# A change to a kernel

A Trainium2 kernel in raw Bass. Each change is traced through the code before it is run; then its result is given, and at the end why.

## The inputs

From the reference program:

~~~python
kernel_name = 'mk_xattn_ffn_d4_seqx_r4_e9e46a'
~~~

The reference program's inputs, by name, type and shape:

~~~text
x: float32 [16, 112, 256]
ctx_1024: float32 [16, 375, 256]
mask_BxS_ik0: int32 [16, 112]
mask_1xSxS2_ff0: float32 [1, 112, 375]
L0_xattn_wq: float32 [256, 256]
L0_xattn_wk: float32 [256, 256]
L0_xattn_wv: float32 [256, 256]
L0_xattn_wo: float32 [256, 256]
L0_xattn_bq: float32 [256]
L0_xattn_bk: float32 [256]
L0_xattn_bv: float32 [256]
L0_xattn_bo: float32 [256]
L0_ffn_Wg: float32 [256, 8]
L0_ffn_W1: float32 [8, 256, 1024]
L0_ffn_b1: float32 [8, 1024]
L0_ffn_W2: float32 [8, 1024, 256]
L0_ffn_b2: float32 [8, 256]
L1_xattn_kernel_q: float32 [1, 1, 256, 256]
L1_xattn_kernel_k: float32 [1, 1, 256, 256]
L1_xattn_kernel_v: float32 [1, 1, 256, 256]
L1_xattn_bias_q: float32 [256]
L1_xattn_bias_k: float32 [256]
L1_xattn_bias_v: float32 [256]
L1_ffn_ln1_g: float32 [256]
L1_ffn_ln1_b: float32 [256]
L1_ffn_Wqkv: float32 [256, 768]
L1_ffn_Wproj: float32 [256, 256]
L1_ffn_ln2_g: float32 [256]
L1_ffn_ln2_b: float32 [256]
L1_ffn_Wgate: float32 [256, 8]
L1_ffn_W1: float32 [8, 256, 1024]
L1_ffn_b1: float32 [8, 1024]
L1_ffn_W2: float32 [8, 1024, 256]
L1_ffn_b2: float32 [8, 256]
L2_xattn_Wq: float32 [256, 1024]
L2_xattn_Wk: float32 [256, 1024]
L2_xattn_Wv: float32 [256, 1024]
L2_xattn_Wo: float32 [1024, 256]
L2_ffn_w_gate: float32 [256, 8]
L2_ffn_b_gate: float32 [8]
L2_ffn_W1: float32 [8, 256, 1024]
L2_ffn_b1: float32 [8, 1024]
L2_ffn_W2: float32 [8, 1024, 256]
L2_ffn_b2: float32 [8, 256]
L3_xattn_W_Query: float32 [256, 1024]
L3_xattn_W_Key: float32 [256, 1024]
L3_xattn_W_Value: float32 [256, 1024]
L3_xattn_W_Output: float32 [1024, 256]
L3_xattn_B_Query: float32 [1024]
L3_xattn_B_Key: float32 [1024]
L3_xattn_B_Value: float32 [1024]
L3_xattn_B_Output: float32 [256]
L3_ffn_router_w: float32 [16, 256]
L3_ffn_router_bias: float32 [16]
L3_ffn_up_proj: float32 [16, 256, 128]
L3_ffn_gate_proj: float32 [16, 256, 128]
L3_ffn_down_proj: float32 [16, 128, 256]
L3_ffn_sh_gate: float32 [256, 256]
L3_ffn_sh_up: float32 [256, 256]
L3_ffn_sh_down: float32 [256, 256]
~~~

## The kernel

This version passes the check below. Parts that the changes do not touch are left out, as marked.

~~~python
from contextlib import ExitStack
import concourse.bass as bass
from concourse import mybir
F32 = mybir.dt.float32
I32 = mybir.dt.int32
U32 = mybir.dt.uint32
BF16 = mybir.dt.bfloat16
F32R = mybir.dt.float32r
ALU = mybir.AluOpType
ACT = mybir.ActivationFunctionType
AX = mybir.AxisListType.X
B, T, D = 16, 112, 256
S, SJ, J = 375, 125, 3
SP = 376
P = 128
DC = D // P
H = 16
# ... lines 18 to 23 left out
        self.sem, self.start = sem, start
    def at(self, n):
        return n + self.start
    def stage_over(self, n):
        self.start += n
class Batch:
    def __init__(self, i, k):
        self.n = 2 * i + k
        self.half = i + k // 2
        self.par = k % 2
        self.i, self.k = i, k
    def __add__(self, d):
        return Batch(self.i, self.k + d)
def before(b, h, d):
    return (b, h - d) if h >= d else (b + -1, h - d + H)
class Core:
    def __init__(self, nc, ctx):
        self.nc, self.ctx, self.counters = nc, ctx, {}
        self.held, self.times_held = {}, 0
        self.bank = [ctx.enter_context(nc.psum_tensor(f"bank{i}", [P, HALF], F32)) for i in range(8)]
    def keep(self, name, shape, dt=F32):
        return self.ctx.enter_context(self.nc.sbuf_tensor(name, shape, dt))
    def counter(self, name):
        if name not in self.counters:
            start = 0 if name in BY_POOL_DMA else CREDIT
            self.counters[name] = Counter(self.ctx.enter_context(self.nc.semaphore(name)), start)
        return self.counters[name]
# ... lines 51 to 81 left out
def cross_attention(nc, core, name, ctx_in, w, dh, mask=None):
    E = H * dh
    EC = E // P
    NQ = -(-EC // 4)
    VW = min(E, HALF)
    NV = J * E // VW
    NOT = -(-EC // 4)
    NY = 2 if EC > 2 else 1
    YW = D // NY
    G = min(H, HALF // dh)
    NG = H // G
    scale = float(dh) ** -0.5
# ... lines 94 to 102 stand in the diff
    first_pieces = ["L0", "L1", "Q0", "Q1", "K0", "K1", "K2", "K3", "K4", "K5", "K6", "K7",
                    "V0", "V1", "V2", "V3", "V4", "V5"]
    every = [p for ps in order.values() for p in ps]
    first_pieces = [p for p in first_pieces if p in every]
    per_batch = {"L": 2, "Q": NQ, "K": EC, "V": NV, "O": NOT, "Y": NY}
    ctx = ExitStack()
    with ctx:
        def sb(n, shape, dt=F32):
            return ctx.enter_context(nc.sbuf_tensor(f"{name}_{n}", shape, dt))
        if wide:
            wq, wo, v = core.held["wq"], core.held["wo"], (core.held["v0"], core.held["v1"])
            wk, wv = v[0][:, 0:DC, :], v[1][:, 0:DC, :]
            wk_hi, wk_lo, wv_hi, wv_lo = (sb(n, [P, DC, E], F32R) for n in ("wk_hi", "wk_lo", "wv_hi", "wv_lo"))
            ctxT = sb("ctxT", [P, DC, SP])
            ctx_hi = [sb(f"ctx_hi{i}", [P, DC, SP], F32R) for i in range(2)]
# ... lines 118 to 129 stand in the diff
            v = [sb(f"v{i}", [P, J, E]) for i in range(2)]
            ctxT = [sb(f"ctxT{i}", [P, DC, S]) for i in range(2)]
            q = [sb(f"q{i}", [P, H, T]) for i in range(2)]
            kT = [sb(f"kT{i}", [P, EC, S]) for i in range(2)]
# ... lines 134 to 136 left out
        probs = [sb(f"probs{i}", [T, S]) for i in range(2)]
        probsT = [sb(f"probsT{i}", [SJ, J, T]) for i in range(2)]
        negmax = [sb(f"negmax{i}", [T, H]) for i in range(2)]
        sums = [sb(f"sums{i}", [T, H]) for i in range(2)]
        inverse = sb("inverse", [T, H])
        o = sb("o", [T, E])
        oT = sb("oT", [P, EC, T])
        if biased:
            bq, bk, bv = (sb(n, [P, EC]) for n in ("bq", "bk", "bv"))
            bo = sb("bo", [1, D])
        if mask:
# ... lines 148 to 151 left out
            keys = sb("keys", [T, S])
            headmask = sb("headmask", [P, P // dh])
            barred = [sb(f"barred{i}", [T, S], BF16) for i in range(2)]
            barred_ready = core.counter("barred_ready")
        weights = core.counter("weights")
        ctx_here = [core.counter(f"ctx_here{i}") for i in range(2)]
# ... lines 158 to 160 left out
        scored = core.counter("scored")
        maxed = core.counter("maxed")
        exped = core.counter("exped")
        turned = core.counter("turned")
        probsT_ready = core.counter("probsT_ready")
        pv_done = core.counter("pv_done")
        o_ready = core.counter("o_ready")
# ... lines 168 to 172 left out
        psS, psT, psO, ring = core.bank[0:2], core.bank[2:4], core.bank[4:6], core.bank[6:8]
# ... lines 174 to 176 left out
        def pieces_at(h, b_first, b_last):
            for p in order.get(h, []):
                if p[0] in "OY":
                    if not b_first:
# ... lines 181 to 183 left out
        def slots(b_first):
# ... lines 185 to 188 left out
            for h in range(H):
                for p, d in pieces_at(h, b_first, False):
# ... lines 191 to 211 left out
        def run(heads, first, last, tail, engine):
            first(Batch(0, 0))
            heads(Batch(0, 0), True, False)
            with engine.Fori(0, (B - 4) // 2) as i:
# ... lines 216 to 221 left out
        with nc.Block() as block:
            @block.sync
            def _(sp):
                if not wide:
# ... lines 226 to 235 left out
                def load(b):
                    sp.dma_start(ctxT[b.par][:, :, :], ctx_in[bass.ds(b.n, 1)].rearrange("a p c s -> p (a c) s"))\
                        .then_inc(ctx_here[b.par].sem, 16)
                if wide:
# ... lines 240 to 250 stand in the diff
                with sp.Fori(0, (B - 2) // 2) as i:
                    for k in (2, 3):
                        b = Batch(i, k)
                        sp.wait_ge(made["V"].sem, made["V"].at(count("V%d" % (NV - 1), b + -2)))
# ... lines 255 to 257 left out
            def _(pe):
                def piece(p, b, slot):
# ... lines 260 to 267 left out
                    elif p[0] == "Q":
                        pe.wait_ge(taken["L"].sem, taken["L"].at(count("L1", b)))
                        cs = range(4 * m, min(4 * m + 4, EC))
# ... lines 271 to 275 left out
                    elif p[0] == "K" and wide:
                        pe.wait_ge(ctx_split.sem, ctx_split.at(b.n + 1))
                        for n, (wt, c) in enumerate(((wk_hi, ctx_hi), (wk_hi, ctx_lo), (wk_lo, ctx_hi))):
                            for k in range(DC):
                                ins = pe.matmul(bank[:, 0:SP], wt[:, k, m * P:(m + 1) * P], c[b.par][:, k, :],
                                                start=(n + k == 0), stop=(n + k == DC + 1))
                    elif p[0] == "V" and wide:
                        pe.wait_ge(ctx_split.sem, ctx_split.at(b.n + 1))
                        j, vn = m // (E // VW), m % (E // VW)
                        for n, (wt, c) in enumerate(((wv_hi, ctx_hi), (wv_lo, ctx_hi), (wv_hi, ctx_lo))):
                            for k in range(DC):
                                ins = pe.matmul(bank[0:SJ, 0:VW], c[b.par][:, k, j * SJ:(j + 1) * SJ],
                                                wt[:, k, vn * VW:(vn + 1) * VW],
                                                start=(n + k == 0), stop=(n + k == DC + 1))
                    elif p[0] == "K":
                        pe.wait_ge(ctx_here[b.par].sem, ctx_here[b.par].at(16 * b.half + 16))
                        for k in range(DC):
                            ins = pe.matmul(bank[:, 0:S], wk[:, k, m * P:(m + 1) * P], ctxT[b.par][:, k, :],
                                            start=(k == 0), stop=(k == DC - 1))
                    elif p[0] == "V":
                        pe.wait_ge(ctx_here[b.par].sem, ctx_here[b.par].at(16 * b.half + 16))
                        j, n = m // (E // VW), m % (E // VW)
                        for k in range(DC):
# ... lines 299 to 305 stand in the diff
                                               o[:, c * P:(c + 1) * P], core.ident[0:T, 0:T])
                    else:
                        pe.wait_ge(taken["O"].sem, taken["O"].at(count("O%d" % (NOT - 1), b)))
                        for c in range(EC):
                            ins = pe.matmul(bank[0:T, 0:YW], oT[:, c, :], wo[:, c, m * YW:(m + 1) * YW],
                                            start=(c == 0), stop=(c == EC - 1 and not biased))
                        if biased:
                            ins = pe.matmul(bank[0:T, 0:YW], core.ones[0:1, 0:T], bo[0:1, m * YW:(m + 1) * YW],
                                            start=False, stop=True)
                    ins.then_inc(made[p[0]].sem, 1)
                def scores(b, h):
# ... lines 317 to 329 stand in the diff
                        pe.wait_ge(taken["K"].sem, taken["K"].at(EC * b.n + EC))
                        pe.wait_ge(barred_ready.sem, barred_ready.at(b.n + 1))
                    pe.matmul(psS[h % 2][0:T, 0:S], core.ident_b[0:T, 0:T], barred[b.par][:, :],
                              start=True, stop=False)
                    pe.matmul(psS[h % 2][0:T, 0:S], q[b.par][:, h, :], kT[b.par][:, h * dh // P, :],
                              start=False, stop=True).then_inc(scored.sem, 1)
                def turn(b, h):
                    pe.wait_ge(exped.sem, exped.at(H * b.n + h + 1))
                    for j in range(J):
                        ins = pe.transpose(psT[h % 2][0:SJ, j * T:(j + 1) * T],
                                           probs[h % 2][:, j * SJ:(j + 1) * SJ], core.ident[0:T, 0:T])
                    ins.then_inc(turned.sem, 1)
                def values(b, h):
                    pe.wait_ge(probsT_ready.sem, probsT_ready.at(H * b.n + h + 1))
                    if h == 0:
                        pe.wait_ge(taken["V"].sem, taken["V"].at(NV * b.n + NV))
                    if h % G == 0:
                        pe.wait_ge(o_ready.sem, o_ready.at(NG * b.n + h // G - 1))
                    bank = psO[(b.par * NG + h // G) % 2]
                    for j in range(J):
                        ins = pe.matmul(bank[0:T, h % G * dh:(h % G + 1) * dh], probsT[h % 2][:, j, :],
                                        v[b.par][0:SJ, j, h * dh:(h + 1) * dh], start=(j == 0), stop=(j == J - 1))
                    ins.then_inc(pv_done.sem, 1)
                def heads(b, b_first, b_last, split_next=True):
                    where = slots(b_first)
                    for h in range(H):
                        scores(b, h)
                        if not (b_first and h < 1):
                            turn(*before(b, h, 1))
                        if not (b_first and h < 2):
                            values(*before(b, h, 2))
                        for p, d in pieces_at(h, b_first, b_last):
                            at, (prior, pd) = where[p] if not b_last else last_where[p]
                            piece(p, b + d, (at, (prior, b + pd)))
                def first(b):
                    where = first_slots()
                    for p in first_pieces:
                        if wide and p in ("K0", "V0"):
                            pe.wait_ge(w_split.sem, w_split.at("KV".index(p[0]) + 1))
                        at, prior = where[p]
                        piece(p, b, (at, prior and (prior[0], b)))
                def tail(b):
                    turn(b, H - 1)
                    values(b, H - 2)
                    values(b, H - 1)
# ... lines 375 to 383 left out
                if mask:
                    pe.wait_ge(setup_done.sem, setup_done.at(1))
                    pe.matmul(psS[0][0:T, 0:B], upto[:, :], stepsf[:, :], start=True, stop=True)\
# ... lines 387 to 390 left out
            def _(act):
                act.preload_act_table(ACT.Exp)
                act.wait_ge(weights.sem, weights.at(16 * nweights))
                def take(p, b, at):
# ... lines 395 to 398 left out
                    if p[0] == "L":
                        ins = act.activation(hT[:, m, :], bank[:, 0:T], ACT.Copy)
                    elif p[0] == "K" and wide:
                        for i in range(2):
                            rows = slice(i * dh, (i + 1) * dh)
                            ins = act.activation(keys_hl[b.par][rows, 2 * m + i, :], bank[rows, 0:SP], ACT.Identity,
                                                 bias=bk[rows, m:m + 1] if biased else 0.0)
                        ins.then_inc(k_high.sem, 1)
                        return
                    elif p[0] == "K":
                        if biased:
                            ins = act.activation(kT[b.par][:, m, :], bank[:, 0:S], ACT.Identity, bias=bk[:, m:m + 1])
                        else:
                            ins = act.activation(kT[b.par][:, m, :], bank[:, 0:S], ACT.Copy)
                    elif p[0] == "V":
                        j, n = m // (E // VW), m % (E // VW)
                        ins = act.activation(v[b.par][0:SJ, j, n * VW:(n + 1) * VW], bank[0:SJ, 0:VW], ACT.Copy)
                    else:
                        cs = range(4 * m, min(4 * m + 4, EC))
                        if biased:
                            for c in cs:
                                ins = act.activation(oT[:, c, :], bank[:, (c - 4 * m) * T:(c - 4 * m + 1) * T],
                                                     ACT.Identity, bias=bv[:, c:c + 1])
                        else:
# ... lines 423 to 432 stand in the diff
                                       accum_out=sums[b.par][:, h:h + 1]).then_inc(exped.sem, 1)
                        for p, d in pieces_at(h, b_first, b_last):
                            take(p, b + d, where[p][0] if not b_last else tails.index(p) % 2)
                def first(b):
                    where = first_slots()
# ... lines 438 to 443 stand in the diff
                run(heads, first, None, tail, act)
            @block.gpsimd
            def _(pool):
                def rstd(b):
# ... lines 448 to 451 left out
                with pool.Fori(0, B - 1) as i:
# ... lines 453 to 456 left out
            def _(dve):
                def x_of(b):
                    return core.x[:, bass.ds(b.n, 1), :].rearrange("t a d -> t (a d)")
# ... lines 460 to 469 left out
                def bar(b):
                    dve.tensor_scalar(barred[b.par][:, :], keys[:, :], last_key[:, bass.ds(b.n, 1)], NEG,
                                      ALU.is_gt, ALU.mult).then_inc(barred_ready.sem, 1)
                def take(p, b, at):
                    bank, m = ring[at], int(p[1])
                    if p[0] not in ("YQK" if wide else "YQ"):
                        return
                    if p[0] == "K":
                        dve.wait_ge(k_high.sem, k_high.at(count(p, b)))
                        for i in range(2):
                            rows, other = slice(i * dh, (i + 1) * dh), slice((1 - i) * dh, (2 - i) * dh)
                            ins = dve.scalar_tensor_tensor(
                                out=keys_hl[b.par][other, 2 * m + i, :], in0=bank[rows, 0:SP],
                                scalar=bk[rows, m:m + 1] if biased else 0.0,
                                in1=keys_hl[b.par][rows, 2 * m + i, :].bitcast(F32), op0=ALU.add, op1=ALU.subtract)
# ... lines 485 to 487 left out
                    if p[0] == "Y":
                        xb = core.x[:, bass.ds(b.n, 1), m * YW:(m + 1) * YW].rearrange("t a d -> t (a d)")
                        ins = dve.tensor_tensor(xb, bank[0:T, 0:YW], xb, ALU.add)
                    elif EC > 2:
                        cs = range(4 * m, min(4 * m + 4, EC))
# ... lines 493 to 501 left out
                    else:
                        HC = P // dh
                        for c in range(EC):
# ... lines 505 to 510 left out
                def split_ctx(b):
                    dve.wait_ge(ctx_here[0].sem, ctx_here[0].at(16 * b.n + 16))
                    dve.tensor_copy(ctx_hi[b.par][:, :, :], ctxT[:, :, :])
                    dve.drain()
                    dve.tensor_tensor(ctx_lo[b.par][:, :, :], ctxT[:, :, :], ctx_hi[b.par][:, :, :].bitcast(F32),
                                      ALU.subtract).then_inc(ctx_split.sem, 1)
# ... lines 517 to 531 stand in the diff
                    dve.wait_ge(scored.sem, scored.at(H * b.n + h + 1))
                    dve.tensor_reduce(negmax[b.par][:, h:h + 1], psS[h % 2][0:T, 0:S], AX, ALU.max,
                                      negate=True).then_inc(maxed.sem, 1)
                def take_probsT(b, h):
                    dve.wait_ge(turned.sem, turned.at(H * b.n + h + 1))
                    dve.tensor_copy(probsT[h % 2][:, :, :],
                                    psT[h % 2][0:SJ, 0:J * T].rearrange("p (j t) -> p j t", t=T))\
                        .then_inc(probsT_ready.sem, 1)
                def divide(b, g):
                    dve.wait_ge(pv_done.sem, pv_done.at(H * b.n + (g + 1) * G))
                    dve.reciprocal(inverse[:, g * G:(g + 1) * G], sums[b.par][:, g * G:(g + 1) * G])
                    dve.drain()
                    bank = psO[(b.par * NG + g) % 2]
                    dve.tensor_tensor(o[:, g * G * dh:(g + 1) * G * dh].rearrange("t (h e) -> t h e", e=dh),
                                      bank[0:T, 0:G * dh].rearrange("t (h e) -> t h e", e=dh),
                                      inverse[:, g * G:(g + 1) * G].unsqueeze(2).broadcast_to([T, G, dh]),
                                      ALU.mult).then_inc(o_ready.sem, 1)
                def heads(b, b_first, b_last, split_next=True):
                    where = slots(b_first)
# ... lines 551 to 557 stand in the diff
                        if h == 3 and not b_first:
                            divide(b + -1, NG - 1)
                        if h == 4 and not b_last:
                            normalise_end(b + 1)
                        if h == 6 and mask and not b_last:
                            bar(b + 1)
                        if wide and not b_last and h in (12, 14):
                            low_queries(b + 1, (h - 12) // 2)
                            dve.drain()
                        if NG == 2 and h == 11:
                            divide(b, 0)
                        for p, d in pieces_at(h, b_first, b_last):
                            take(p, b + d, where[p][0] if not b_last else tails.index(p) % 2)
                        if wide and not b_last:
# ... lines 572 to 575 left out
                def first(b):
                    if wide:
# ... lines 578 to 583 left out
                    where = first_slots()
                    for p in first_pieces:
                        take(p, b, where[p][0])
                        if wide and p[0] == "Q":
                            high_queries(b, int(p[1]))
# ... lines 589 to 595 stand in the diff
                        take(p, b, where[p][0])
                dve.wait_ge(weights.sem, weights.at(16 * nweights))
                if wide:
                    for whole, low, high in ((wk, wk_lo, wk_hi), (wv, wv_lo, wv_hi)):
                        dve.tensor_copy(high[:, :, :], whole)
                        dve.drain()
                        dve.tensor_tensor(low[:, :, :], whole, high[:, :, :].bitcast(F32), ALU.subtract)\
                            .then_inc(w_split.sem, 1)
                    dve.memset(ctxT[:, :, S:SP], 0.0)
                    dve.drain()
                if biased and EC > 2:
                    dve.tensor_scalar(bq[:, :], bq[:, :], scale, None, ALU.mult)
                if mask:
                    dve.tensor_copy(stepsf[:, :], steps[:, :]).then_inc(setup_done.sem, 1)
                    dve.wait_ge(cums.sem, cums.at(1))
                    dve.tensor_copy(last_key[:, :], psS[0][0:T, 0:B]).then_inc(setup_done.sem, 1)
                dve.drain()
                run(heads, first, None, tail, dve)
        weights.stage_over(16 * nweights)
        if wide:
            ctx_here[0].stage_over(16 * B)
            w_split.stage_over(2)
# ... lines 618 to 623 stand in the diff
        for s in (var_ready, rstd_ready, normed_ready):
            s.stage_over(B)
        for s in (scored, maxed, exped, turned, probsT_ready, pv_done):
            s.stage_over(B * H)
        o_ready.stage_over(B * NG)
        if mask:
            barred_ready.stage_over(B)
# ... lines 631 to 641 left out
def batch_row(t, b):
    return t[:, bass.ds(b.n, 1), :].rearrange("t a d -> t (a d)")
def pair_loop(engine, body, n):
    with engine.Fori(0, n // 2) as i:
        body(Batch(i, 0))
        body(Batch(i, 1))
def route(nc, core, name, w, E, topk, how, tile):
# ... lines 649 to 656 left out
    with ctx:
        def sb(n, shape, dt=F32):
            return ctx.enter_context(nc.sbuf_tensor(f"{name}_route_{n}", shape, dt))
# ... lines 660 to 691 left out
        slots_ready = core.counter("o_ready")
# ... lines 693 to 709 left out
        with nc.Block() as block:
            @block.sync
            def _(sp):
                for dst, s in loads:
                    sp.dma_start(dst[tuple([slice(None)] * len(dst.shape))], s).then_inc(weights.sem, 16)
# ... lines 715 to 753 left out
            def _(act):
                act.preload_act_table(ACT.Exp)
                def body(b):
                    act.wait_ge(made_L.sem, made_L.at(b.n + 1))
                    src_ = psL[b.par][:, 0:DC * T].rearrange("p (k t) -> p k t", t=T)
                    act.activation(hT[b.par][:, :, :], src_, ACT.Copy).then_inc(taken_L.sem, 1)
                    if tile:
                        act.activation(batch_row(core.held["h_all"], b), normed[b.par][:, :], ACT.Copy).then_inc(kept_copy.sem, 1)
                    else:
                        act.activation(core.held["hT_all"][:, :, bass.ds(b.n * T, T)], src_, ACT.Copy).then_inc(kept_copy.sem, 1)
# ... lines 764 to 910 left out
def expert_tiles(nc, core, name, w, tile, NT, func, dynamic):
# ... lines 912 to 915 left out
    with ctx:
        def sb(n, shape, dt=F32):
            return ctx.enter_context(nc.sbuf_tensor(f"{name}_{n}", shape, dt))
# ... lines 919 to 935 left out
        def rows(dram, t):
            return dram[bass.ds(t.n * tile, tile), :].rearrange("(c p) d -> p c d", p=CW)
        with nc.Block() as block:
            @block.sync
            def _(sp):
                def store(t):
                    sp.dma_start(rows(slots_out, t), ys[t.par][:, :, :]).then_inc(stored[t.par].sem, 16)
                def load(t, wait):
                    if wait:
                        sp.wait_ge(xT_made.sem, xT_made.at(t.n - 1))
                    sp.dma_start(xs[t.par][:, :, :], rows(slots_in, t)).then_inc(x_here[t.par].sem, 16)
# ... lines 947 to 1014 left out
            def _(act):
                act.preload_act_table(func)
                def take_xT(t):
                    act.wait_ge(xT_made.sem, xT_made.at(t.n + 1))
                    act.activation(xT[:, 0, :], psX[0][:, 0:tile], ACT.Copy)
                    act.activation(xT[:, 1, :], psX[1][:, 0:tile], ACT.Copy).then_inc(xT_taken.sem, 1)
# ... lines 1021 to 1050 left out
def combine(nc, core, name, topk, next_loads=()):
# ... lines 1052 to 1085 left out
def dense_experts(nc, core, name, w, NE):
    GT, GB = 4 * T, 4
    NG = B // GB
    ctx = ExitStack()
    with ctx:
        def sb(n, shape, dt=F32):
            return ctx.enter_context(nc.sbuf_tensor(f"{name}_{n}", shape, dt))
# ... lines 1093 to 1103 left out
        with nc.Block() as block:
# ... lines 1105 to 1120 left out
            def _(pe):
# ... lines 1122 to 1136 left out
                def down(e, g):
                    pe.wait_ge(u_taken.sem, u_taken.at(NG * e.n + (g + 1)))
# ... lines 1139 to 1150 left out
            def _(act):
                act.preload_act_table(ACT.Silu)
                def body(e):
                    for g in range(NG):
                        act.wait_ge(g_made.sem, g_made.at(NG * e.n + (g + 1)))
                        act.wait_ge(u_taken.sem, u_taken.at(NG * e.n + (g - 1)))
# ... lines 1157 to 1159 left out
            def _(dve):
                def mix(e, g):
                    dve.wait_ge(g_taken.sem, g_taken.at(NG * e.n + (g + 1)))
                    dve.wait_ge(u_made.sem, u_made.at(NG * e.n + (g + 1)))
# ... lines 1164 to 1188 left out
def relu_attention(nc, core, name, ctx_in, w):
    scale = float(D) ** -0.5
    ctx = ExitStack()
    with ctx:
        def sb(n, shape, dt=F32):
            return ctx.enter_context(nc.sbuf_tensor(f"{name}_{n}", shape, dt))
# ... lines 1195 to 1197 left out
        ctxT = [sb(f"ctxT{i}", [P, DC, S]) for i in range(2)]
# ... lines 1199 to 1206 left out
        ctx_here = [core.counter(f"ctx_here{i}") for i in range(2)]
# ... lines 1208 to 1210 left out
        scored = core.counter("scored")
# ... lines 1212 to 1216 left out
        psL, psQ, psK, psV, psS, psY = (core.bank[0], core.bank[1], core.bank[2:4], core.bank[4:6], core.bank[6],
# ... lines 1218 to 1225 left out
        with nc.Block() as block:
            @block.sync
            def _(sp):
                for dst, s in loads:
                    sp.dma_start(dst[tuple([slice(None)] * len(dst.shape))], s).then_inc(weights.sem, 16)
                def load(b):
                    sp.dma_start(ctxT[b.par][:, :, :], ctx_in[bass.ds(b.n, 1)].rearrange("a p c s -> p (a c) s"))\
                        .then_inc(ctx_here[b.par].sem, 16)
                load(Batch(0, 0))
                load(Batch(0, 1))
                with sp.Fori(0, (B - 2) // 2) as i:
                    for k in (2, 3):
                        b = Batch(i, k)
                        sp.wait_ge(made["V"].sem, made["V"].at(J * (b.n - 1)))
# ... lines 1240 to 1247 left out
            def _(pe):
                pe.wait_ge(weights.sem, weights.at(16 * len(loads)))
                def keys(b):
                    pe.wait_ge(ctx_here[b.par].sem, ctx_here[b.par].at(16 * b.half + 16))
# ... lines 1252 to 1270 left out
                def values(b, j):
                    pe.wait_ge(taken["V"].sem, taken["V"].at(J * b.n + (j - 1)))
# ... lines 1273 to 1283 left out
                def heads(b, last):
# ... lines 1285 to 1290 left out
                    ins.then_inc(scored.sem, 1)
# ... lines 1292 to 1299 left out
                    pe.wait_ge(taken["V"].sem, taken["V"].at(J * b.n + J))
# ... lines 1301 to 1307 left out
            def _(act):
# ... lines 1309 to 1318 left out
                def take_values(b, j):
                    act.wait_ge(made["V"].sem, made["V"].at(J * b.n + (j + 1)))
# ... lines 1321 to 1341 left out
            def _(dve):
# ... lines 1343 to 1350 left out
                def heads(b, last):
                    if not last:
                        normalise_start(dve, stats, batch_row(core.x, b + 1), var_ready)
                    dve.wait_ge(scored.sem, scored.at(b.n + 1))
# ... lines 1355 to 1374 left out
def self_attention(nc, core, name, w):
    HG, G = 4, 4
    ctx = ExitStack()
    with ctx:
        def sb(n, shape, dt=F32):
            return ctx.enter_context(nc.sbuf_tensor(f"{name}_{n}", shape, dt))
# ... lines 1381 to 1393 left out
        probsT = [sb(f"probsT{i}", [T, G, T]) for i in range(2)]
# ... lines 1395 to 1403 left out
        scored, maxed = core.counter("scored"), core.counter("maxed")
        exped, turned = core.counter("exped"), core.counter("turned")
        probsT_ready, pv_done = core.counter("probsT_ready"), core.counter("pv_done")
        o_ready = core.counter("o_ready")
        qk_made, rope_done = core.counter("qkv_made"), core.counter("rope_done")
# ... lines 1409 to 1415 left out
        psS, psT, psO = core.bank[4:6], core.bank[6], core.bank[7]
# ... lines 1417 to 1424 left out
        with nc.Block() as block:
            @block.sync
            def _(sp):
                for dst, s in loads:
                    sp.dma_start(dst[tuple([slice(None)] * len(dst.shape))], s).then_inc(weights.sem, 16)
# ... lines 1430 to 1436 left out
            def _(pe):
# ... lines 1438 to 1446 left out
                def project_qk(b):
                    pe.wait_ge(taken["L"].sem, taken["L"].at(b.n + 1))
                    pe.wait_ge(rope_done.sem, rope_done.at(b.n))
# ... lines 1450 to 1459 left out
                def turn_rotated(b, before_):
                    pe.wait_ge(rope_done.sem, rope_done.at(b.n + 1))
# ... lines 1462 to 1468 left out
                def scores(b, g):
# ... lines 1470 to 1475 left out
                    pe.matmul(psS[g % 2][0:T, 0:G * T], qT[b.par][:, g // 2, :], keys[b.par][:, G * g:G * g + G, :],
                              start=False, stop=True).then_inc(scored.sem, 1)
                def turn(b, g):
# ... lines 1479 to 1481 left out
                    ins.then_inc(turned.sem, 1)
                def values(b, g):
                    pe.wait_ge(probsT_ready.sem, probsT_ready.at(HG * b.n + (g + 1)))
                    if g == 0:
                        pe.wait_ge(taken["V"].sem, taken["V"].at(b.n + 1))
                        pe.wait_ge(o_ready.sem, o_ready.at(b.n))
# ... lines 1488 to 1492 left out
                def turn_outputs(b, after):
                    pe.wait_ge(o_ready.sem, o_ready.at(b.n + 1))
# ... lines 1495 to 1548 left out
            def _(act):
# ... lines 1550 to 1557 left out
                def take_values(b):
                    act.wait_ge(made["V"].sem, made["V"].at(b.n + 1))
                    act.activation(v[b.par][:, :], psV[0:T, 0:D], ACT.Copy).then_inc(taken["V"].sem, 1)
# ... lines 1561 to 1575 left out
                def take_probsT(b, g):
                    act.wait_ge(turned.sem, turned.at(HG * b.n + (g + 1)))
                    act.activation(probsT[g % 2][:, :, :], psT[0:T, 0:G * T].rearrange("p (h t) -> p h t", t=T),
                                   ACT.Copy).then_inc(probsT_ready.sem, 1)
# ... lines 1580 to 1610 left out
            def _(dve):
# ... lines 1612 to 1625 left out
                def rotate(b):
# ... lines 1627 to 1634 left out
                    dve.tensor_tensor(turned_q[:, :, :], turned_q[:, :, :], turned_by[:, :, :], ALU.add)\
                        .then_inc(rope_done.sem, 1)
# ... lines 1637 to 1644 left out
                def group_max(b, g):
                    dve.wait_ge(scored.sem, scored.at(HG * b.n + (g + 1)))
# ... lines 1647 to 1649 left out
                def divide(b):
# ... lines 1651 to 1653 left out
                    dve.tensor_tensor(o[:, :].rearrange("t (h e) -> t h e", e=16),
                                      psO[0:T, 0:D].rearrange("t (h e) -> t h e", e=16),
                                      inverse[:, :].unsqueeze(2).broadcast_to([T, H, 16]), ALU.mult)\
                        .then_inc(o_ready.sem, 1)
# ... lines 1658 to 1707 left out
        for s in (normed_ready, o_ready, qk_made, rope_done, r_made, keys_ready, q_ready, *made.values(), *taken.values()):
            s.stage_over(B)
        for s in (scored, maxed, exped, turned, probsT_ready, pv_done):
            s.stage_over(HG * B)
def decoder(nc, a, out):
    with ExitStack() as ctx:
        core = Core(nc, ctx)
        core.start_sem = ctx.enter_context(nc.semaphore("start_sem"))
        core.x = core.keep("x", [T, B, D])
        core.ident = core.keep("ident", [P, P])
        core.ident_b = core.keep("ident_b", [P, P], BF16)
        core.neg_half = core.keep("neg_half", [P, 1])
        core.ones = core.keep("ones", [P, P])
        core.gate = core.keep("gate", [T, 2, B])
        core.slot_in, core.slot_out = core.keep("slot_in", [T, 2, B], U32), core.keep("slot_out", [T, 2, B], U32)
        core.eid = core.keep("eid", [1, 32], I32)
        core.filled_sem = ctx.enter_context(nc.semaphore("filled_sem"))
        core.zeroed_sem = ctx.enter_context(nc.semaphore("zeroed_sem"))
        core.slots_in = nc.dram_tensor("slots_in", [4 * B * T, D], F32, kind="Internal").ap()
        core.slots_out = nc.dram_tensor("slots_out", [TILES["L0"] * TILE, D], F32, kind="Internal").ap()
        core.consts, core.tiles = a, TILES
# ... lines 1729 to 1738 left out
CAPACITY = 2 * B * T // 8
TILES = {"L0": (2 * B * T - 8) // TILE + 8, "L1": 8, "L2": (B * T - 8) // TILE + 8}
BY_POOL_DMA = ["scattered"] + [f"gathered{r}" for r in range(8)]
SIGNALS = (["start_loaded", "stored", "weights", "ctx_here0", "ctx_here1", "var_ready", "rstd_ready", "normed_ready",
# ... lines 1743 to 1749 stand in the diff
    l3 = {n: a["L3_" + n] for n in ("wq", "wk", "wv", "wo", "bq", "bk", "bv", "bo")}
    m = {n: a[n] for n in ("steps", "upto", "keys", "headmask")}
    f0 = {n: a["F0_" + n] for n in ("wg", "w1", "b1", "w2", "b2")}
    f1 = {n: a["F1_" + n] for n in ("wg", "w1", "b1", "w2", "b2", "g", "b")}
# ... lines 1754 to 1769 left out
    def combine_and_attend(name, topk, next_name, w):
        def steps():
# ... lines 1772 to 1775 left out
            cross_attention(nc, core, next_name, a["ctxT"], w, 64)
        E = 64 * H
        held({"wq": [P, DC, E], "wo": [P, E // P, D], "v0": [P, J, E], "v1": [P, J, E]}, steps)
# ... lines 1779 to 1781 left out
    route_L1, tiles_L1 = sparse("L1", f1, 2, "cap", CAPACITY, ACT.Gelu, False)
    return [
        lambda: held({"zeros": [T, B, D]},
                     lambda: load_start(nc, core, a["x"], a["ident"]),
                     lambda: cross_attention(nc, core, "L0", a["ctxT"], l0, 16, m)),
        lambda: run_all(*sparse("L0", f0, 2, "pair", TILE, ACT.Relu, True),
                        lambda: combine(nc, core, "L0c", 2)),
        lambda: relu_attention(nc, core, "L1x", a["ctxT"], x1),
        lambda: run_all(lambda: held({"y": [T, B, D]}, lambda: self_attention(nc, core, "L1s", s1), route_L1),
                        tiles_L1, lambda: combine_and_attend("L1", 2, "L2", l2)),
# ... lines 1792 to 1797 left out
def lay_out(inputs):
    import numpy as np
    def rows(w):
# ... lines 1801 to 1808 left out
    a["ctxT"] = np.ascontiguousarray(i["ctx_1024"].reshape(B, S, DC, P).transpose(0, 3, 2, 1))
    a["steps"] = np.ascontiguousarray(i["mask_BxS_ik0"].T)
    a["upto"] = np.triu(np.ones((T, T), np.float32))
    a["keys"] = np.arange(S, dtype=np.float32)
    a["headmask"] = np.where(np.arange(P)[:, None] // 16 == np.arange(8)[None, :], 0.25, 0.0).astype(np.float32)
    for n in ("wq", "wk", "wv", "wo"):
        a["L0_" + n] = rows(i["L0_xattn_" + n].T)
# ... lines 1816 to 1818 left out
    for n in ("wq", "wk", "wv", "wo"):
        a["L2_" + n] = rows(i["L2_xattn_W" + n[1]])
    for n, m in (("q", "Query"), ("k", "Key"), ("v", "Value"), ("o", "Output")):
        a["L3_w" + n] = rows(i["L3_xattn_W_" + m])
# ... lines 1823 to 1873 left out
~~~

## The check

Each version is built for the chip and then run in the instruction-level simulator with its race detector on. The run must end, and the outputs must be finite and agree with the reference within bounds. A version can fail by a data race, a semaphore race, a deadlock, NaN or inf, wrong values, a read of memory that it has not written, or a refusal by the build. The simulator fills memory that was never written with NaN and refuses most reads of bytes that still belong to an earlier tile.

## Change 1, to the kernel above

~~~diff
--- before.py
+++ after.py
@@ -94,9 +94,9 @@
     biased = "bk" in w
     wide = EC > 2
     if wide:
-        order = {0: ["V0"], 1: ["V1"], 2: ["V2"], 3: ["K0"], 4: ["O0", "K1"], 5: ["O1", "K2"], 6: ["Y0"],
-                 7: ["L0", "L1", "K3"], 8: ["Y1"], 9: ["V3"], 10: ["Q0"], 11: ["K4", "K5"], 12: ["Q1"],
-                 13: ["K6", "K7"], 14: ["V4"], 15: ["V5"]}
+        order = {0: ["V0"], 1: ["K0"], 2: ["V1"], 3: ["K1", "O0"], 4: ["V2"], 5: ["K2", "O1"], 6: ["Y0"],
+                 7: ["L0", "L1", "K3"], 8: ["Y1"], 9: ["K4", "K5"], 10: ["Q0"], 11: ["V3"], 12: ["Q1"],
+                 13: ["V4"], 14: ["K6", "K7"], 15: ["V5"]}
     else:
         order = {0: ["K0"], 2: ["K1"], 5: ["O0"], 7: ["Y0", "L0", "L1"], 9: ["Q0"], 10: ["V0"],
                  12: ["V1"], 14: ["V2"]}
@@ -118,12 +118,13 @@
             ctx_lo = [sb(f"ctx_lo{i}", [P, DC, SP], F32R) for i in range(2)]
             keys_hl = [sb(f"keys_hl{i}", [P, H, SP], F32R) for i in range(2)]
             q_hh = [sb(f"q_hh{i}", [P, H, T], F32R) for i in range(2)]
-            q_lo = [sb(f"q_lo{i}", [P, EC, T], F32R) for i in range(2)]
+            q_ll = [sb(f"q_ll{i}", [P, H, T], F32R) for i in range(2)]
             q = sb("q", [P, 4, T])
             w_split = core.counter("w_split")
             ctx_split = core.counter("ctx_split")
             k_high = core.counter("k_high")
             q_split = core.counter("q_split")
+            q_copied = core.counter("q_copied")
         else:
             wq, wk, wv = (sb(n, [P, DC, E]) for n in ("wq", "wk", "wv"))
             wo = sb("wo", [P, EC, D])
@@ -240,11 +241,31 @@
                     def load_wide(b):
                         sp.dma_start(ctxT[:, :, 0:S], ctx_in[bass.ds(b.n, 1)].rearrange("a p c s -> p (a c) s"))\
                             .then_inc(ctx_here[0].sem, 16)
+                    def next_ctx(b):
+                        sp.wait_ge(ctx_split.sem, ctx_split.at(b.n))
+                        load_wide(b)
+                    def copy_queries(b):
+                        for m in range(NQ):
+                            sp.wait_ge(q_split.sem, q_split.at(NQ * b.n + (m + 1)))
+                            for part in (q_hh, q_ll):
+                                for i in range(2):
+                                    rows, other = slice(i * dh, (i + 1) * dh), slice((1 - i) * dh, (2 - i) * dh)
+                                    heads_ = slice(8 * m + i, 8 * m + 8, 2)
+                                    sp.dma_start(part[b.par][other, heads_, :].bitcast(F32),
+                                                 part[b.par][rows, heads_, :].bitcast(F32)).then_inc(q_copied.sem, 16)
                     load_wide(Batch(0, 0))
-                    with sp.Fori(0, B - 1) as i:
-                        sp.wait_ge(ctx_split.sem, ctx_split.at(i + 1))
-                        sp.dma_start(ctxT[:, :, 0:S], ctx_in[bass.ds(i + 1, 1)].rearrange("a p c s -> p (a c) s"))\
-                            .then_inc(ctx_here[0].sem, 16)
+                    next_ctx(Batch(0, 1))
+                    next_ctx(Batch(0, 2))
+                    copy_queries(Batch(0, 0))
+                    next_ctx(Batch(0, 3))
+                    copy_queries(Batch(0, 1))
+                    with sp.Fori(0, (B - 4) // 2) as i:
+                        next_ctx(Batch(i, 4))
+                        copy_queries(Batch(i, 2))
+                        next_ctx(Batch(i, 5))
+                        copy_queries(Batch(i, 3))
+                    copy_queries(Batch(0, B - 2))
+                    copy_queries(Batch(0, B - 1))
                     return
                 load(Batch(0, 0))
                 load(Batch(0, 1))
@@ -299,7 +320,7 @@
                             ins = pe.matmul(bank[0:SJ, 0:VW], ctxT[b.par][:, k, j * SJ:(j + 1) * SJ],
                                             wv[:, k, n * VW:(n + 1) * VW], start=(k == 0), stop=(k == DC - 1))
                     elif p[0] == "O":
-                        pe.wait_ge(o_ready.sem, o_ready.at(NG * b.n + NG))
+                        pe.wait_ge(o_ready.sem, o_ready.at(NG * b.n + (m + 1 if wide else NG)))
                         cs = range(4 * m, min(4 * m + 4, EC))
                         for c in cs:
                             ins = pe.transpose(bank[:, (c - 4 * m) * T:(c - 4 * m + 1) * T],
@@ -317,13 +338,13 @@
                     if wide:
                         at, c = h * dh % P, h * dh // P
                         if c % 4 == 0 and at == 0:
-                            pe.wait_ge(q_split.sem, q_split.at(NQ * b.n + (c // 4 + 1)))
+                            pe.wait_ge(q_copied.sem, q_copied.at(64 * NQ * b.n + 64 * (c // 4 + 1)))
                         if at == 0:
                             pe.wait_ge(taken["K"].sem, taken["K"].at(EC * b.n + (c + 1)))
                         pe.matmul(psS[h % 2][0:T, 0:SP], q_hh[b.par][:, h, :], keys_hl[b.par][:, h, :],
                                   start=True, stop=False)
-                        pe.matmul(psS[h % 2][0:T, 0:SP], q_lo[b.par][at:at + dh, c, :],
-                                  keys_hl[b.par][at:at + dh, h, :], start=False, stop=True).then_inc(scored.sem, 1)
+                        pe.matmul(psS[h % 2][0:T, 0:SP], q_ll[b.par][:, h, :], keys_hl[b.par][:, h, :],
+                                  start=False, stop=True).then_inc(scored.sem, 1)
                         return
                     if h == 0:
                         pe.wait_ge(taken["Q"].sem, taken["Q"].at(NQ * b.n + NQ))
@@ -423,10 +444,17 @@
                             ins = act.activation(oT[:, cs[0]:cs[-1] + 1, :],
                                                  bank[:, 0:len(cs) * T].rearrange("p (c t) -> p c t", t=T), ACT.Copy)
                     ins.then_inc(taken[p[0]].sem, 1)
+                def take_probsT(b, h):
+                    act.wait_ge(turned.sem, turned.at(H * b.n + h + 1))
+                    act.activation(probsT[h % 2][:, :, :],
+                                   psT[h % 2][0:SJ, 0:J * T].rearrange("p (j t) -> p j t", t=T), ACT.Copy)\
+                        .then_inc(probsT_ready.sem, 1)
                 def heads(b, b_first, b_last, split_next=True):
                     where = slots(b_first)
                     tails = [p for p in every if p[0] in "OY"]
                     for h in range(H):
+                        if wide and not (b_first and h < 1):
+                            take_probsT(*before(b, h, 1))
                         act.wait_ge(maxed.sem, maxed.at(H * b.n + h + 1))
                         act.activation(probs[h % 2][:, :], psS[h % 2][0:T, 0:S],
                                        ACT.Exp, bias=negmax[b.par][:, h:h + 1],
@@ -438,6 +466,8 @@
                     for p in first_pieces:
                         take(p, b, where[p][0])
                 def tail(b):
+                    if wide:
+                        take_probsT(b, H - 1)
                     where = last_slots()
                     for p in [p for p in every if p[0] in "OY"]:
                         take(p, b, where[p][0])
@@ -517,15 +547,13 @@
                 def high_queries(b, m):
                     dve.drain()
                     for i in range(2):
-                        rows, other = slice(i * dh, (i + 1) * dh), slice((1 - i) * dh, (2 - i) * dh)
-                        for to in (rows, other):
-                            dve.tensor_copy(q_hh[b.par][to, 8 * m + i:8 * m + 8:2, :],
-                                            q[rows, :, :])
+                        rows = slice(i * dh, (i + 1) * dh)
+                        dve.tensor_copy(q_hh[b.par][rows, 8 * m + i:8 * m + 8:2, :], q[rows, :, :])
                 def low_queries(b, m):
                     dve.drain()
                     for i in range(2):
                         rows = slice(i * dh, (i + 1) * dh)
-                        ins = dve.tensor_tensor(q_lo[b.par][rows, 4 * m:4 * m + 4, :], q[rows, :, :],
+                        ins = dve.tensor_tensor(q_ll[b.par][rows, 8 * m + i:8 * m + 8:2, :], q[rows, :, :],
                                                 q_hh[b.par][rows, 8 * m + i:8 * m + 8:2, :].bitcast(F32), ALU.subtract)
                     ins.then_inc(q_split.sem, 1)
                 def head_max(b, h):
@@ -551,7 +579,7 @@
                     tails = [p for p in every if p[0] in "OY"]
                     for h in range(H):
                         head_max(b, h)
-                        if not (b_first and h < 1):
+                        if not wide and not (b_first and h < 1):
                             take_probsT(*before(b, h, 1))
                         if h == 1 and not b_last:
                             normalise_start(b + 1)
@@ -589,7 +617,8 @@
                             low_queries(b, int(p[1]))
                             dve.drain()
                 def tail(b):
-                    take_probsT(b, H - 1)
+                    if not wide:
+                        take_probsT(b, H - 1)
                     divide(b, NG - 1)
                     where = last_slots()
                     for p in [p for p in every if p[0] in "OY"]:
@@ -618,6 +647,7 @@
             ctx_split.stage_over(B)
             k_high.stage_over(B * EC)
             q_split.stage_over(B * NQ)
+            q_copied.stage_over(64 * B * NQ)
         else:
             for s in ctx_here:
                 s.stage_over(16 * B // 2)
@@ -1743,7 +1773,7 @@
             "scored", "maxed", "exped", "turned", "probsT_ready", "pv_done", "o_ready", "setup_done", "cums",
             "kept_copy", "scattered", "w_here0", "w_here1", "y_stored0", "y_stored1"]
            + [f"{m}_{c}" for m in ("made", "taken") for c in "LQKVOYGH"] + [f"gathered{r}" for r in range(8)]
-           + ["qkv_made", "rope_done", "barred_ready", "w_split", "ctx_split", "k_high", "q_split"])
+           + ["qkv_made", "rope_done", "barred_ready", "w_split", "ctx_split", "k_high", "q_split", "q_copied"])
 def STAGES(nc, core, a):
     l0 = {n: a["L0_" + n] for n in ("wq", "wk", "wv", "wo", "bq", "bk", "bv", "bo")}
     l2 = {n: a["L2_" + n] for n in ("wq", "wk", "wv", "wo")}
~~~

### Trace

1. Hunks in order.
- `order` (wide): V, K and O pieces move between heads; this affects `ring` slots.
- Buffers: `q_lo` `[P, EC, T]` becomes `q_ll` `[P, H, T]`, two copies. New counter `q_copied`.
- SP: `next_ctx` and `copy_queries` replace the old loop. Four SBUF-to-SBUF DMAs per m all increment `q_copied` by 16.
- PE piece O: waits for `o_ready` at m+1 instead of NG.
- PE `scores`: waits on `q_copied` at 64 per m. The second matmul uses all 128 rows of `q_ll` and `keys_hl`.
- ACT gains `take_probsT` (heads, tail); DVE drops it when wide.
- DVE `high_queries` writes only its own rows; `low_queries` writes `q_ll`.
- `stage_over(64 * B * NQ)` and a new name in `SIGNALS`.

2. Sizes for the wide layer: dh=64, E=1024, EC=8, NQ=2, VW=512, NV=6, NOT=2, NY=2, G=8, NG=2. Space: `q_ll` takes 2*16*112*4 = 14336 bytes against 7168 before, so growth is 7168. Main printed items: x 16384, held weights and v 40960, four split weights 32768, ctx buffers 15040, `keys_hl` 48128, `q_hh` and `q_ll` 28672, q 1792, probs and probsT 5688, o and oT 7680. That is 197112. Small tiles and constants add perhaps 5 KB, while the Trainium skill gives about 208 KiB usable (212992). Roughly 10 KB remains, although some allocations are left out.

3. Order table. K pieces still run K0..K7 (heads 1,3,5,7,9,9,14,14) and V pieces V0..V5 (0,2,4,11,13,15), so cumulative counts on `taken["K"]` and `taken["V"]` keep their meaning. For batch b+1 all K and V pieces are done by head 15 of batch b. Q0 lands in `q` at head 10 and is consumed by `low_queries(b+1, 0)` at head 12, before the Q1 take at head 12. The slot computation is in lines left out.

4. O wait. O0 at head 3 waits for `NG * b.n + 1`, meaning `divide(b, 0)`. It transposes columns 0..511 of `o`, and group 0 writes `g * G * dh` = 0..511. O1 waits for both groups and reads 512..1023. The next writer of `o`, `divide(b,0)` at h == 11, runs after O0 and O1 on PE at heads 3 and 5; `pv_done` for head 7 comes later on PE, so the overwrite is ordered.

5. Could ACT's `take_probsT` deadlock? At head h, ACT waits for `turned` of h-1. PE issues `turn(h-1)` at its head h after `scores(h)`, and that turn needs only `exped` of h-1, which ACT gave in the previous trip. Head 0 of a later batch takes head 15 of b-1 by `before`. The tail takes head 15 after PE's tail turn. No cycle there.

6. Buffers under that move. `probsT[h%2]` is rewritten after `turned` for h; PE issued `values(h-2)` before `turn(h)` and completes matmuls in order. `psT[h%2]` is rewritten by `turn(h+2)`, which waits for `exped` of h+2, after ACT's `take_probsT(h)` in its FIFO. ACT may read PSUM and write SBUF. `probs[h%2]` is rewritten at exp h, after ACT waited for `turned` h-1, later than `turn(h-2)`. Closed.

7. Numerics and writers of the score operands. `q_hh` own rows come from `high_queries`, `q_ll` own rows from `low_queries`, other rows from the DMA. Rows i*64.. with heads `8m+i` step 2: four heads for each i, both halves covered for m=0,1. `keys_hl` holds high keys in own rows and low keys in the other. Summing q_hi and q_lo against both gives the full product. The DMA shape is [64, 4, 112] on both sides, 4 bytes wide, float32 through `bitcast`, so there is no cast on an HWDGE queue.

8. SP order. Sequence: load 0, ctx 1, ctx 2, copy 0, ctx 3, copy 1, then i=0: ctx 4, copy 2, ctx 5, copy 3; i=5: ctx 14, copy 12, ctx 15, copy 13; then copies 14 and 15. Every batch appears once. `next_ctx(Batch(0,2))` needs the split of batch 1 before copy 0. If that split sat in heads of batch 0 it would hang, since head 0's scores need copy 0. V0 of batch 1 is due at head 0 of batch 0, which suits a split of batch 1 in `first`; the lines 572 to 583 are left out, so this stays open but looks intended.

9. Overwrites by the copies. Copy for b+2 follows `q_split` for b+2, given at heads 12 and 14 of b+1, after DVE saw `scored` of those heads; PE's reads of batch b are finished. Own rows rewritten from head 11 of b+1 on come after all `q_copied` of batch b were required at head 8 of b. Safe if the counts mean what they say, which is the next matter.

10. Question: can the wait for m=0 be met by DMAs of m=1? `copy_queries` runs `sp.wait_ge(q_split.sem, q_split.at(NQ * b.n + (m + 1)))`, then four `dma_start(...).then_inc(q_copied.sem, 16)`. Before m=1, SP waits only for `q_split` to reach 2 (batch 0), never for `q_copied`. DVE produces that second `q_split` from Q1, `high_queries` and `low_queries`, none of which waits for `q_copied`. So with batch 0, eight DMAs worth 128 may be in flight together on one semaphore.

11. PE at head 0 waits for `64 * NQ * b.n + 64 * (c // 4 + 1)` = 64. The Trainium skill says completion is not FIFO per issuing engine, and that two DMAs in flight sharing a semaphore can let an earlier wait pass through the later DMA's increments. Three m=0 DMAs (48) plus 16 early engine completions, some of them from m=1 DMAs, meet 64 while the fourth m=0 copy is still writing `q_ll`. PE would then read those rows at head 0 or 1. The wait at 128 for head 8 is sound, since batch 1's copies need DVE past head 12.

12. A middle batch, b=5: threshold 128*5+64 = 704. `low_queries(5,0)` comes at head 12 of batch 4 and `low_queries(5,1)` at head 14. Time makes m=0 likely to finish first, but no instruction between depends on it; PE's wait comes only at head 0 of batch 5, after both groups may have been issued. The ambiguity recurs each batch. By contrast `ctx_here[0]` has one DMA in flight, gated by `ctx_split`.

13. Weighing. First met is the m=0 wait on `q_copied` in `scores`: increments of different DMAs can satisfy it with nothing ordering them, which is a semaphore race independent of timing luck in values. A consequent data race on `q_hh`/`q_ll` is the same fault further on. Deadlock from the SP order is possible only through unseen lines. The forecast is a semaphore race.

Verdict before the run: it fails with a semaphore race (chance of passing: 17 in 100).

### Result

The version failed with a semaphore race.

~~~text
SemaphoreRace: PE (I-7324) waits for semaphore $157 q_copied >= 128, which can be met by SP (I-7076) (incremented it to 80), SP (I-7077) (incremented it to 96), SP (I-7078) (incremented it to 112), SP (I-7079) (incremented it to 128) and also by SP (I-7081) (incremented it to 144), SP (I-7082) (incremented it to 160), SP (I-7083) (incremented it to 176), SP (I-7084) (incremented it to 192): on hardware the wait may pass after either.
~~~

## Trying a fix

Steps 10 and 11 found this. The message's 128 is step 11's 64 plus a likely credit of 64; I-7076 to I-7079 are the m=0 copies, I-7081 to I-7084 the m=1 copies. SP must await each group before issuing the next.

~~~diff
--- before.py
+++ after.py
@@ -248,4 +248,5 @@
                         for m in range(NQ):
                             sp.wait_ge(q_split.sem, q_split.at(NQ * b.n + (m + 1)))
+                            sp.wait_ge(q_copied.sem, q_copied.at(64 * (NQ * b.n + m)))
                             for part in (q_hh, q_ll):
                                 for i in range(2):
~~~

Every group's increments now come after all increments that an earlier `q_copied` wait counts, across m and batches, so neither PE wait can be met by a later group. The new wait depends only on copies already issued, so it adds no cycle, and no space or totals change. The first wait asks for `at(0)`, the initial credit. The remaining risk is a second fault in the reordered pieces or left-out lines. Chance of passing: 85 in 100.

The patched version passed the check.

The run shows that the check finds no fault left; the patched version was not run on a chip. The patch cures the race but adds more order than needed, giving up the overlap of the m=0 and m=1 copies. "SP must await each group" is too strong: a counter for each m would do, and at m=0 PE's wait at head 8 of the batch before, through `scored` and `q_split`, already orders the copies.

## Why change 1 failed

The deciding rule is in the Trainium skill's DMA page: DMAs finish out of order, and another DMA's increments can fill the count. A wait for the first group is safe against later increments only when those are ordered after it, or after the increments that it counts. A chip could therefore read unlanded `q_hh` or `q_ll` rows; not run. Before the change, PE waited on `q_split`, incremented by DVE, with no DMA copies.

The trace in hindsight. Step 10 decided it, with step 11's sum 48 + 16 = 64; the message confirms that pairing.

Step 11 has one false detail. It says that with the fourth m=0 copy late, PE would read those rows "at head 0 or 1". That copy is `q_ll` with i=1, covering heads 1, 3, 5 and 7, so head 1 is the first harmed; head 0 needs a late i=0 copy.

Step 8 left a possible hang on unprinted lines; the patched version keeps that order of calls on SP and ends, which settles it for the simulator. The buffers of step 2 and the ACT move in steps 5 and 6 are unchanged in the patched version, so the space suffices and the move holds there. Step 9 relies on head 11 for `high_queries`, whose call is left out.

To carry over. When compute writes are replaced by DMA copies in groups that signal one semaphore, check whether a later group can be issued both before the wait on the earlier group has passed and before the earlier copies have landed. If it can, reaching the threshold for the earlier group does not prove that its copies have landed.
